# A change to a kernel

A Trainium2 kernel in raw Bass. Each change is traced through the code before it is run; then its result is given, and at the end why.

## The inputs

From the reference program:

~~~python
kernel_name = 'mk_cond_resid_d4_seqx_r2_0bb943'
~~~

The reference program's inputs, by name, type and shape:

~~~text
x: float32 [8, 512, 512]
fside_BxSxS_0: float32 [8, 512, 512]
itok_B_18_1004: int32 [8]
itok_B_0_5: int32 [8]
itok_B_0_8: int32 [8]
itok_B_0_3: int32 [8]
L0_cond_Wq: float32 [512, 512]
L0_cond_bq: float32 [512]
L0_cond_Wk: float32 [512, 512]
L0_cond_bk: float32 [512]
L0_cond_Wv: float32 [512, 512]
L0_cond_bv: float32 [512]
L0_cond_Wo: float32 [512, 512]
L0_cond_bo: float32 [512]
L0_cond_b_prev: float32 [1, 1, 512]
L0_cond_b_self: float32 [1, 1, 512]
L1_cond_braak_embed: float32 [6, 512]
L2_cond_W1: float32 [10, 512, 128]
L2_cond_b1: float32 [10, 128]
L2_cond_W2: float32 [10, 128, 512]
L2_cond_b2: float32 [10, 512]
L2_cond_gamma: float32 [10, 512]
L2_cond_beta: float32 [10, 512]
L3_cond_lora_A: float32 [4, 16, 512]
L3_cond_lora_B: float32 [4, 512, 16]
L3_cond_lang_embed: float32 [4, 512]
~~~

## The kernel

This version passes the check below. Parts that the changes do not touch are left out, as marked.

~~~python
from contextlib import ExitStack
import numpy as np
import concourse.bass as bass
from concourse import mybir
F32 = mybir.dt.float32
F16 = mybir.dt.float16
I32 = mybir.dt.int32
ALU = mybir.AluOpType
ACT = mybir.ActivationFunctionType
AX_X = mybir.AxisListType.X
B, S, D = 8, 512, 512
H, DH = 16, 32
P = 128
NT = S // P
ND = D // P
NG, NJ = H // 4, 4
NSTEP = NG * NT
STAGES, LANGS, A, RLANGS, RANK = 6, 10, 128, 4, 16
SCALE = 1.0 / float(DH) ** 0.5
EPS = 1e-5
WS = 64.0
BIG = 32768.0
def as_pair(value):
    half = np.array([value, value], np.float16)
    return float(half.view(np.float32)[0])
BIG_PAIR, ONE_PAIR = as_pair(BIG), as_pair(1.0)
RS = 1024.0
PS = 1024.0
MASK_ROW = 3 * DH
SHIFT_ROW = MASK_ROW + 1
DMAS_PER_STACK = 3 * NJ * 16
LOW_ROW = 32
LR = 32
NROWS = LOW_ROW + H
def parts(step):
    return [("PART", n, step) for n in range(PARTS - 1)] + [step]
def order_mid(tail, head):
    adapters = []
    if tail:
# ... lines 40 to 52 left out
    for kind in ("VS", "V"):
# ... lines 54 to 62 left out
    for i, step in enumerate(slots):
# ... lines 64 to 76 left out
        if step[0] in ("K", "Q"):
# ... lines 78 to 83 left out
    return out + [a for a in adapters if a] + ([] if sums else [("SROW",)])
OPEN = (32, 26, 26, 26)
F16_AFTER = 12
PARTS = 6
WEIGHTS_AT = (("K", 0), ("Q", 1), ("K", 2))
NORMS_AT = (5, 7, 8, 9)
NEWTON = 15
NORM_PIECES = 6
ORDER_L1 = ([("WOP", 1), ("WOP", 2), ("WO", 0), ("WO", 1), ("WOP", 3), ("X1T", 0), ("X1T", 1), ("WO", 2),
             ("WO", 3), ("S1", 0), ("X1T", 2), ("S1", 1), ("X1T", 3), ("P1T", 0), ("S1", 2),
             ("P1T", 1), ("PV1", 0), ("S1", 3), ("P1T", 2), ("PV1", 1), ("P1T", 3), ("PV1", 2), ("PV1", 3)])
def home_banks():
    home = {}
    n = m = 0
    for step in order_mid(False, True):
        if step[0] in ("Q", "K", "KS", "VS", "V"):
            home[step] = n % 2
            n += 1
        elif step[0] == "SMAX":
            home[step] = (4, 6)[m // 2 % 2]
            m += 1
    home.update({("MROW",): 4, ("SROW",): 6, ("PREPB",): 2, ("PREPA",): 3})
    for g in range(NG):
        home.update({("SELF", g): 3, ("NORMS", g): 2, ("SELFW", g): 3, ("PV", g): g % 2})
        home.update({("ST", g, k, u): (4, 6)[u] for k in range(NT) for u in range(2)})
    for t in range(NT):
        home.update({("WO", t): (4, 6)[t // 2], ("X1T", t): t % 2, ("P1T", t): t % 2, ("S1", t): 2 + t % 2,
                     ("PV1", t): (4, 6)[t % 2], ("NIN", t): (4, 6)[t % 2], ("IN", NT + t): 2 + t % 2})
        home.update({(kind, t): 2 for kind in ("X2T", "HID", "ADP", "X3T", "LOW", "LORA")})
    return home
def order_attention():
    order = []
    for g in range(NG):
        for k in range(NT):
            order += [("ST", g, k, 0), ("ST", g, k, 1)]
        order += [("PV", g), ("NORMS", g), ("SELFW", g)]
    return order + [("PREPB",), ("PREPA",)]
ADAPTER_BANKS = (2, 3, 0, 1)
def order_last():
    norm = {t: [("NORM", t, n) for n in range(NORM_PIECES)] for t in (0, 2)}
    cut = ORDER_L1.index(("PV1", 1)) + 1
    return (ORDER_L1[:cut]
            + [("X2T", 0), ("P1T", 3), ("HID", 0), ("X2T", 1), ("PV1", 2), ("ADP", 0), ("HID", 1), ("SQ", 0),
               ("PV1", 3), ("ADP", 1), ("SQ", 1), ("X2T", 2)] + norm[0]
            + [("HID", 2), ("X2T", 3), ("SCALE", 0), ("HID", 3), ("X3T", 0), ("SCALE", 1), ("ADP", 2), ("LOW", 0),
               ("X3T", 1), ("SQ", 2), ("ADP", 3), ("LOW", 1), ("SQ", 3)] + norm[2]
            + [("LORA", 0), ("LORA", 1), ("SCALE", 2), ("X3T", 2), ("SCALE", 3), ("LOW", 2), ("X3T", 3),
               ("LORA", 2), ("LOW", 3), ("LORA", 3)])
ADAPTER_STEPS = set(order_mid(True, False))
def plan_banks():
    home = home_banks()
    where, count = {}, {k: int(k == 2) for k in (0, 1, 2, 3, 4, 6)}
    def give(step, b, k=None):
        if step in home:
            k = home[step] if k is None else k
            where[step, b] = (k, count[k])
            count[k] += 1
    for n in range(NT):
        give(("NIN", n), -1)
    for step in order_mid(False, True):
        give(step, 0)
    for i in range(B):
        for step in order_attention():
# ... lines 147 to 156 left out
HOME, WHERE = plan_banks()
def build_program(nc, x, f, len_, stage_, lang_, rlang_, Wq, bq, Wk, bk, Wv, bv, Wo, bo, b_prev, b_self,
                  embed, W1, b1, W2, b2, gamma, beta, lora_A, lora_B, lang_embed, out):
    ctx = ExitStack()
    with ctx:
        def sb(name, shape, dt=F32):
            return ctx.enter_context(nc.sbuf_tensor(name, shape, dt))
        def sem(name):
            return ctx.enter_context(nc.semaphore(name))
# ... lines 166 to 179 left out
        xT = sb("xT", [P, 2, ND, S], F16)
        fT = sb("fT", [P, 2, ND, S], F16)
# ... lines 182 to 185 left out
        KQ = sb("KQ", [P, NJ, NG, 2, S], F16)
        V = sb("V", [P, NT, D])
# ... lines 188 to 191 left out
        big = sb("big", [P, 2, NJ, S])
# ... lines 193 to 196 left out
        p1_both = sb("p1_both", [P, 2, 2, S])
# ... lines 198 to 211 left out
        smallb = sb("smallb", [P, ND, RANK])
        smallb4 = sb("smallb4", [P, ND, ND, LR])
        erow = sb("erow", [NT, P])
        lowB = sb("lowB", [P, D])
        idx = sb("idx", [1, 4 * B], I32)
        lens_i = sb("lens_i", [B, 1], I32)
        lens_f = sb("lens_f", [B, 1])
        aT = xT
        t1, t2 = y[:, 0, :], y[:, 1, :]
        p1 = p1_both[:, 0]
        p1T = p1_both[:, 1].bitcast(F16).rearrange("p a (h k n) -> p a h k n", h=2, k=NT)
        self2 = p1_both[0:H, 0]
        shift = p1_both[0:H, 1, 0, 0:S // 2].bitcast(F16)
        spread = p1_both[:].rearrange("p a b n -> p (a b) n")
        norms = q1[0:H]
        head_rows32 = t2[0:NROWS, :].rearrange("p (g n) -> p g n", g=NG)
        W_ORDER = (1, 0, 2, 3)
        x2T, xb, x3T, junk = big[:, 0, 0:2], big[:, 0, 2:4], big[:, 1, 0:2], big[:, 1, 2:4]
        stage32 = [big[:, n].rearrange("p a n -> p (a n)").rearrange("p (a n) -> p a n", a=ND) for n in range(2)]
        stage32 += [x1, V]
        kpos = t1[0:B, :]
        mask16 = vsT[0:B, 0, 0:S // 2].bitcast(F16)
        mask_dram = nc.dram_tensor("mask_rows", (B, S), F16, kind="Internal").ap()
        lone = {k: ctx.enter_context(nc.psum_tensor(f"bank{k}", [P, 512], F32)) for k in range(4)}
        pair = {k: ctx.enter_context(nc.psum_tensor(f"banks{k}", [P, 2, 512], F32)) for k in (4, 6)}
        full = {k: sem(f"full{k}") for k in (0, 1, 2, 3, 4, 6)}
        free = {k: sem(f"free{k}") for k in (0, 1, 2, 3, 4, 6)}
        def place(step, b):
            return WHERE[step, b] if (step, b) in WHERE else (HOME[step], None)
        def bank(step, b=0):
            k = place(step, b)[0]
            return lone[k] if k < 4 else pair[k]
        def tile_of(step, b):
            view = bank(step, b)
            return view[:, 0, :] if len(view.shape) == 3 else view[:, :]
        def wait_free(eng, step, b):
            k, c = place(step, b)
            eng.wait_ge(free[k], c)
        def wait_half_free(eng, step, b):
            k, c = place(step, b)
            eng.wait_ge(free[k], c - 1)
        def wait_full(eng, step, b):
            k, c = place(step, b)
            eng.wait_ge(full[k], c + 1)
        def wait_read(eng, step, b):
            k, c = place(step, b)
            eng.wait_ge(free[k], c + 1)
        def done(step, b=0):
            return full[place(step, b)[0]]
        def read(step, b=0):
            return free[place(step, b)[0]]
        vec_in = sem("vec_in")
# ... lines 264 to 267 left out
        W_HALVES = 2
# ... lines 269 to 285 left out
        x_lo = sem("x_lo")
        xt_in = sem("xt_in")
        ft_in = sem("ft_in")
        f_hi = sem("f_hi")
        f_lo = sem("f_lo")
# ... lines 291 to 296 left out
        MAXIMA = H * NT
# ... lines 298 to 311 left out
        emb_in = sem("emb_in")
        par_in = sem("par_in")
        x_bo = sem("x_bo")
        q1_done = sem("q1_done")
        q1_hi = sem("q1_hi")
        max1 = sem("max1")
        sum1 = sem("sum1")
        rec1 = sem("rec1")
        p1_hi = sem("p1_hi")
        xb_done = sem("xb_done")
        xg_done = sem("xg_done")
        mean_done = sem("mean_done")
        sq_done = sem("sq_done")
        newton = sem("newton")
        normed = sem("normed")
        scaled = sem("scaled")
        x3_done = sem("x3_done")
        stored = sem("stored")
        def wait_used(eng, n, i):
            g, k = divmod(n, NT)
            if k == NT - 1:
                wait_full(eng, ("PV", g), i)
            else:
                eng.wait_ge(pv_done, i * NG * (NT - 1) + g * (NT - 1) + k + 1)
        in_loop = nc.Block()
        block = ctx.enter_context(in_loop)
        def hi_lo(eng, out_ap, left, right, first=True, last=True, part=None):
            pairs = [(l[lh], r[rh]) for l, r in zip(left, right) for lh, rh in ((0, 0), (1, 0), (0, 1))]
            each = len(pairs) // PARTS
            at = range(len(pairs)) if part is None else range(part * each, (part + 1) * each)
            for n in at:
                mm = eng.matmul(out_ap, pairs[n][0], pairs[n][1], start=(first and n == 0),
                                stop=(last and n == len(pairs) - 1))
            return mm
        @block.gpsimd
        def _(eng):
# ... lines 348 to 368 left out
            def split(high, low, src, high_done, count, low_done):
                eng.tensor_tensor(high, src, ones[:, 0:1].to_broadcast([P, S]), ALU.mult).then_inc(high_done, 1)
                eng.wait_ge(high_done, count)
                eng.tensor_tensor(low, src, high, ALU.subtract).then_inc(low_done, 1)
            def mid(tail, head, i, order=None):
                b = i + 1 if tail else i
                for step in order or order_mid(tail, head):
                    if step[0] == "F16":
                        n = step[1]
                        wait_full(eng, ("IN", NT + n), b)
                        split(split16[:, 0, n, 0, :], split16[:, 0, n, 1, :], tiles_in[:, n, :], f_hi, n + 1, f_lo)
                    elif step[0] == "HALF":
                        g, k = step[2], int(step[1] == "K")
                        wait_read(eng, step[1:], b)
                        if g >= 2:
                            eng.wait_ge(stacked[g - 2], b * DMAS_PER_STACK + DMAS_PER_STACK)
                        elif tail:
                            eng.wait_ge(stacked[NG - 2 + g], i * DMAS_PER_STACK + DMAS_PER_STACK)
                        hi = 0 if k else 2
                        split(half[:, g % 2, hi, :], half[:, g % 2, hi + 1, :], qk32[:, 2 if k else g % 2, :],
                              qk_hi, b * 2 * NG + 2 * g + 2 - k, qk_lo)
                    elif step[0] == "X2T":
                        t = step[1]
                        if t >= 2:
                            wait_read(eng, ("ADP", t - 2), i)
                        else:
                            wait_used(eng, NSTEP - 1, i)
                        if t == 0:
                            eng.wait_ge(par_in, i * 96 + 96)
                        wait_read(eng, ("PV1", t), i)
                        eng.tensor_tensor(xb[:, t % 2, :], x1[:, t, :], b2r[:, :], ALU.add).then_inc(xb_done, 1)
                    elif step[0] == "NORM" and step[2] == 0:
                        for t in (step[1], step[1] + 1):
                            wait_full(eng, ("X2T", t), i)
                            eng.wait_ge(xb_done, i * NT + t + 1)
                            eng.tensor_tensor(x1[:, t, :], x1[:, t, :], br[:, :], ALU.add).then_inc(xg_done, 1)
                    elif step[0] == "SCALE":
                        t = step[1]
                        eng.wait_ge(normed, i * NT + t + 1)
                        eng.tensor_tensor(y[:, t % 2, :], y[:, t % 2, :], gr[:, :], ALU.mult).then_inc(scaled, 1)
                        eng.wait_ge(scaled, i * NT + t + 1)
                        eng.wait_ge(xg_done, i * NT + t + 1)
                        eng.tensor_tensor(x1[:, t, :], y[:, t % 2, :], x1[:, t, :], ALU.add).then_inc(x3_done, 1)
            def split_x(i):
                b = i + 1
                if i >= 1:
                    wait_full(eng, ("PV1", NT - 1), i - 1)
                for n in range(NT):
                    eng.wait_ge(tile_in[n], b * 32 + 16)
                    split(split16[:, b % 2, n, 0, :], split16[:, b % 2, n, 1, :], tiles_in[:, n, :],
                          x_hi, i * NT + n + 1, x_lo)
            def split_f(i):
                b = i + 1
                for n in range(NT):
                    if n == 0:
                        eng.wait_ge(xt_in, i * NT * 16 + NT * 16)
                    eng.wait_ge(tile_in[n], b * 32 + 32)
                    split(split16[:, b % 2, n, 0, :], split16[:, b % 2, n, 1, :], tiles_in[:, n, :],
                          f_hi, b * NT + n + 1, f_lo)
            def add_bo(i):
                eng.wait_ge(x_in, i * 16 + 16)
                for t in range(NT):
                    eng.tensor_tensor(x1[:, t, :], x1[:, t, :], bo_rows[:, :], ALU.add).then_inc(x_bo, 1)
# ... lines 432 to 441 left out
        def _(eng):
            def load_weight(n):
                w = (Wk, Wq, Wv, Wo)[n]
                eng.dma_start(stage32[n][:, :, :], w.rearrange("(t p) n -> p t n", p=P)).then_inc(w_in[n], 16)
            def load_tile(n, b):
                src = x if n < NT else f
                t = n % NT
                if isinstance(b, int):
                    rows = src[b, t * P:(t + 1) * P, :]
                else:
                    rows = src[bass.ds(b, 1), t * P:(t + 1) * P, :].rearrange("a p n -> (a p) n")
                eng.dma_start(tiles_in[:, t, :], rows).then_inc(tile_in[t], 16)
            def whole(src, b):
                if isinstance(b, int):
                    return src[b].rearrange("(t p) n -> p t n", p=P)
                return src[bass.ds(b, 1), :, :].rearrange("a (t p) n -> p (a t) n", p=P)
            def mid(tail, head, i, order=None):
                b = i + 1 if tail else i
                for step in order or order_mid(tail, head):
                    if step[0] == "HALF":
                        g, k = step[2], int(step[1] == "K")
                        if g == 0 and k:
                            row = mask_dram[bass.ds(b, 1), :] if tail else mask_dram[b:b + 1, :]
                            if tail:
                                wait_full(eng, ("ST", NG - 1, NT - 1, 1), i)
                            else:
                                eng.wait_ge(stack_rows, 2)
                            eng.dma_start(KQ[MASK_ROW:MASK_ROW + 1, :, :, 0, :].rearrange("o j g n -> o (j g) n"),
                                          row.to_broadcast([H, S]).rearrange("(o h) n -> o h n", o=1)
                                          ).then_inc(mask_in, 16)
                        if not k:
                            eng.wait_ge(qk_lo, b * 2 * NG + 2 * g + 2)
                            for r, parts in enumerate((slice(0, 3, 2), slice(1, 3), slice(0, 4, 3))):
                                for j in range(NJ):
                                    eng.dma_start(KQ[r * DH:(r + 1) * DH, j, g, :, :],
                                                  half[j * DH:(j + 1) * DH, g % 2, parts, :]
                                                  ).then_inc(stacked[g], 16)
                    elif step[0] == "MROW":
                        wait_read(eng, step, b)
                        eng.dma_start(KQ[SHIFT_ROW:SHIFT_ROW + 1, :, :, 1, :].rearrange("o j g n -> o (j g) n"),
                                      shift[:, :]).then_inc(shift_in, 16)
                    elif step[0] == "LORA":
                        t = step[1]
                        wait_read(eng, step, i)
                        if isinstance(i, int):
                            dst = out[i, t * P:(t + 1) * P, :]
                        else:
                            dst = out[bass.ds(i, 1), t * P:(t + 1) * P, :].rearrange("a p n -> (a p) n")
                        eng.dma_start(dst, x1[:, t, :]).then_inc(stored, 16)
            def params(i):
                stage = eng.value_load(idx[0:1, bass.ds(i, 1)], min_val=0, max_val=STAGES - 1)
                lang = eng.value_load(idx[0:1, bass.ds(i + B, 1)], min_val=0, max_val=LANGS - 1)
                rlang = eng.value_load(idx[0:1, bass.ds(i + 2 * B, 1)], min_val=0, max_val=RLANGS - 1)
                eng.wait_ge(norms_done, i + 1)
                eng.dma_start(x1[:, :, :], whole(x, i)).then_inc(x_in, 16)
                eng.dma_start(erow[:, :], embed[bass.ds(stage, 1), :].rearrange("a (t p) -> (a t) p", p=P)
                              ).then_inc(prep_in, 16)
                eng.dma_start(small[0:RANK, :], lora_A[bass.ds(rlang, 1), :, :].rearrange("a r n -> (a r) n")
                              ).then_inc(prep_in, 16)
                eng.dma_start(smallb[:, :, :], lora_B[bass.ds(rlang, 1), :, :].rearrange("a (t p) r -> p (a t) r", p=P)
                              ).then_inc(prep_in, 16)
                eng.dma_start(w1[:, :, :], W1[bass.ds(lang, 1), :, :].rearrange("a (t p) n -> p (a t) n", p=P)
                              ).then_inc(par_in, 16)
                eng.dma_start(w2[:, :], W2[bass.ds(lang, 1), :, :].rearrange("a p n -> (a p) n")).then_inc(par_in, 16)
                eng.dma_start(b1c[:, :], b1[bass.ds(lang, 1), :].rearrange("a (p o) -> (a p) o", o=1)
                              ).then_inc(par_in, 16)
                for dst, src in ((b2r, b2), (gr, gamma), (br, beta)):
                    eng.dma_start(dst[:, :], src[bass.ds(lang, 1), :].to_broadcast([P, D])).then_inc(par_in, 16)
            def language_row(i):
                rlang = eng.value_load(idx[0:1, bass.ds(i + 2 * B, 1)], min_val=0, max_val=RLANGS - 1)
                wait_read(eng, ("PREPB",), i)
                eng.dma_start(lowB[RANK:RANK + 1, :], lang_embed[bass.ds(rlang, 1), :]).then_inc(emb_in, 16)
            def load_f(i):
                for n in range(NT):
                    if i < 0:
                        wait_full(eng, ("NIN", n), i)
                    else:
                        eng.wait_ge(x_lo, i * NT + n + 1)
                    load_tile(n + NT, i + 1)
            def turn(big_t, n, b, landed):
                eng.dma_start_transpose(big_t[:, :, :, n * P:(n + 1) * P].rearrange("p h d n -> p (h d) n"),
                                        split16[:, b % 2, n, :, :].rearrange("p h n -> p (h n)")).then_inc(landed, 16)
            def turn_tiles(i):
                b = i + 1
                wait_full(eng, ("WO", NT - 1), i)
                for n in range(NT):
                    eng.wait_ge(x_lo, i * NT + n + 1)
                    turn(xT, n, b, xt_in)
                wait_full(eng, ("S1", NT - 1), i)
                for n in range(NT):
                    eng.wait_ge(f_lo, b * NT + n + 1)
                    turn(fT, n, b, ft_in)
            def prefetch(i):
                for t in range(NT):
                    eng.wait_ge(f_lo, i * NT + t + 1)
                    load_tile(t, i + 1)
            for t in range(NT):
                load_tile(t, 0)
            load_weight(0)
            load_f(-1)
            load_weight(1)
# ... lines 543 to 546 left out
                load_weight(n)
            eng.wait_ge(mask_out, 16)
            eng.wait_ge(idx_in, 48)
            mid(False, True, 0)
            for i in range(B - 1):
                params(i)
                prefetch(i)
                language_row(i)
                load_f(i)
                turn_tiles(i)
                mid(True, True, i)
            params(B - 1)
            language_row(B - 1)
            mid(True, False, B - 1, [step for step in order_last() if step in ADAPTER_STEPS])
            eng.wait_ge(stored, B * NT * 16)
        @block.scalar
        def _(eng):
            def weight_high(n):
                eng.wait_ge(w_in[n], 16)
                for d in range(0, ND, ND // W_HALVES):
                    at = slice(d, d + ND // W_HALVES)
                    eng.activation(w_hi[:, W_ORDER[n], at, :], stage32[n][:, at, :], ACT.Copy, scale=WS
                                   ).then_inc(w_hi_done, 1)
            def take_high(step, b, big_t):
                n = step[1] % NT
                wait_full(eng, step, b)
                eng.activation(big_t[:, 0, :, n * P:(n + 1) * P], tile_of(step, b).rearrange("p (t n) -> p t n", t=ND),
                               ACT.Copy).then_inc(in_hi, 1)
            def mid(tail, head, i, order=None):
                b = i + 1 if tail else i
                for step in order or order_mid(tail, head):
# ... lines 578 to 580 left out
                    elif kind in ("Q", "K"):
# ... lines 582 to 595 left out
                        eng.activation(qk32[:, 2 if k else g % 2, :], bank(step, b)[:, :], ACT.Identity,
                                       bias=(bias_k if k else bias_q)[:, g:g + 1],
                                       scale=1.0 / WS if k else SCALE / WS).then_inc(read(step, b), 1)
                        if not tail and step in WEIGHTS_AT:
                            weight_high(WEIGHTS_AT.index(step) + 1)
                    elif kind == "VS":
                        wait_full(eng, step, b)
                        eng.activation(vsT[:, step[1], :], bank(step, i)[:, :], ACT.Copy, scale=1.0 / WS
                                       ).then_inc(read(step, i), 1)
                    elif kind == "V":
                        wait_full(eng, step, b)
                        eng.activation(V[:, step[1], :], bank(step, i)[:, :], ACT.Copy, scale=1.0 / WS
                                       ).then_inc(read(step, i), 1)
                    elif kind == "SMAX":
                        _, g, u, v = step
# ... lines 611 to 613 left out
                        eng.activation(bank(step, i)[:, v, :], bank(step, i)[:, v, :], ACT.Exp, bias=nmx[:, t, h:h + 1],
                                       accum_out=esum[:, t, h:h + 1]).then_inc(read(step, i), 1)
                    elif kind == "NEG":
                        wait_full(eng, ("SELF", NG - 1), b)
                        if tail:
                            eng.wait_ge(norms_done, b)
                        for t in range(NT):
                            op = eng.activation(self2[:, 0, t * P:(t + 1) * P], lone[3][t * DH:t * DH + H, 0:P],
                                                ACT.Copy, scale=-1.0)
                        op.then_inc(read(("SELF", 0)), NG)
                    elif kind == "SROW":
                        eng.wait_ge(self_diff, b * 2 + 2)
                        eng.activation(self2[:, :, :], self2[:, :, :], ACT.Exp).then_inc(self_exp, 1)
                    elif kind == "X2T":
                        t = step[1]
                        wait_full(eng, step, i)
                        eng.activation(x2T[:, t % 2, :], bank(step, i)[:, :], ACT.Copy).then_inc(read(step, i), 1)
                    elif kind == "HID":
                        t = step[1]
# ... lines 633 to 635 left out
                        eng.activation(hT[:, t % 2, :], bank(step, i)[:, 0:P], ACT.Relu, bias=b1c[:, :]
                                       ).then_inc(read(step, i), 1)
                    elif kind == "SQ":
                        t = step[1]
# ... lines 640 to 642 left out
                    elif kind == "LOW":
                        t = step[1]
                        wait_full(eng, step, i)
                        eng.activation(lowT[:, t % 2, :], bank(step, i)[:, 0:P], ACT.Identity,
                                       bias=ident[:, RANK:RANK + 1]
                                       ).then_inc(read(step, i), 1)
            def attention(i):
                wait_free(eng, ("NORMS", 0), i)
                for n in range(NSTEP):
# ... lines 652 to 654 left out
                    for u in range(2):
                        step = ("ST", g, k, u)
                        wait_full(eng, step, i)
                        eng.activation(big[:, n % 2, 2 * u:2 * u + 2, :], bank(step)[:, :, :], ACT.Exp
                                       ).then_inc(read(step), 1)
                wait_full(eng, ("PREPB",), i)
                eng.activation(lowB[:, :], lone[2][:, :], ACT.Copy).then_inc(read(("PREPB",)), 1)
                wait_full(eng, ("PREPA",), i)
                eng.activation(ecol[:, :], lone[3][:, 0:NT + ND * LR], ACT.Copy).then_inc(read(("PREPA",)), 1)
            def layer1(i, head, order=ORDER_L1):
                for step in order:
                    kind = step[0]
                    t = step[-1]
                    if kind == "X1T":
                        wait_full(eng, step, i)
                        eng.activation(q1T[:, t % 2, 0, :, :], bank(step, i)[:, :].rearrange("p (t n) -> p t n", t=ND),
                                       ACT.Copy).then_inc(q1_hi, 1)
                    elif kind == "WO":
                        wait_read(eng, ("PREPA",), i)
                        wait_read(eng, step, i)
                        if t >= 2:
                            wait_full(eng, ("X1T", t - 2), i)
                        eng.activation(q1[:, t % 2, :], x1[:, t, :], ACT.Identity, bias=ecol[:, t:t + 1]
                                       ).then_inc(q1_done, 1)
                    elif kind == "S1":
                        eng.wait_ge(max1, i * NT + t + 1)
                        if t >= 2:
                            wait_full(eng, ("P1T", t - 2), i)
                        eng.activation(p1[:, t % 2, :], bank(step, i)[:, :], ACT.Exp, bias=nmax[:, t % 2:t % 2 + 1],
                                       accum_out=rsum[:, t % 2:t % 2 + 1]).then_inc(read(step, i), 1)
                    elif kind == "P1T":
                        wait_full(eng, step, i)
                        if t >= 2:
                            wait_full(eng, ("PV1", t - 2), i)
                        eng.activation(p1T[:, t % 2, 0, :, :], bank(step, i)[:, :].rearrange("p (t n) -> p t n", t=NT),
                                       ACT.Copy, scale=PS).then_inc(p1_hi, 1)
            for n, v in enumerate((bq, bk, bv, b_self, b_prev)):
                flat = v if len(v.shape) == 1 else v.rearrange("a c n -> (a c n)")
                eng.dma_start(vecs[4 * n:4 * n + 4, :], flat.rearrange("(t p) -> t p", p=P)).then_inc(vec_in, 16)
            eng.dma_start(lens_i[:, :], len_.rearrange("(n a) -> n a", a=1)).then_inc(len_in, 16)
            for n, v in enumerate((stage_, lang_, rlang_)):
                eng.dma_start(idx[:, n * B:(n + 1) * B], v.rearrange("(a n) -> a n", a=1)).then_inc(idx_in, 16)
            for n in range(NT):
                take_high(("NIN", n), -1, xT)
            weight_high(0)
# ... lines 700 to 711 left out
        def _(eng):
# ... lines 713 to 720 left out
            def vectors16():
                both = cols[:, 12:20].rearrange("p (v d) -> p d v", v=2)
                eng.wait_ge(free[2], 1)
                eng.tensor_copy(vec16[:, :, 0, :], both).then_inc(vec_hi, 1)
                eng.wait_ge(vec_hi, 1)
                eng.tensor_tensor(vec16[:, :, 1, :], both, vec16[:, :, 0, :], ALU.subtract).then_inc(vec_lo, 1)
            eng.wait_ge(full[2], 1)
            eng.tensor_copy(cols[:, :], lone[2][:, 0:20]).then_inc(free[2], 1)
            vectors16()
            def mask_and_rows():
                eng.wait_ge(len_in, 16)
                eng.tensor_copy(lens_f[:, :], lens_i[:, :]).then_inc(len_cast, 1)
                eng.wait_ge(len_cast, 1)
                eng.wait_ge(sel_ready, 2 + 2 * NG)
                eng.tensor_scalar(mask16, kpos, lens_f[:, 0:1], -BIG, ALU.is_ge, ALU.mult).then_inc(mask_made, 1)
                eng.tensor_copy(head_rows[:, :, :], head_rows32[:, :, :]).then_inc(rows_ready, 1)
            def weight_low(n):
                for m in range(W_HALVES):
                    at = slice(m * ND // W_HALVES, (m + 1) * ND // W_HALVES)
                    eng.wait_ge(w_hi_done, W_HALVES * n + m + 1)
                    eng.scalar_tensor_tensor(out=w_lo[:, W_ORDER[n], at, :], in0=stage32[n][:, at, :], scalar=WS,
                                             in1=w_hi[:, W_ORDER[n], at, :], op0=ALU.mult, op1=ALU.subtract
                                             ).then_inc(w_lo_done, 1)
            sums = prod[:, 0:4 * NG].rearrange("p (n g) -> p n g", n=4)
            def halves(n):
                return pair[4 + 2 * n][:, 0, 0:2 * (2 - n) * NG].rearrange("p (g h v) -> p h v g", g=NG, h=2)
            def biases_k():
                of = halves(0)
                eng.wait_ge(bias_full, 1)
                eng.scalar_tensor_tensor(out=sums[:, 0, :], in0=of[:, 0, 1, :], scalar=1.0 / WS, in1=cols[:, 4:8],
                                         op0=ALU.mult, op1=ALU.add).then_inc(sums_done, 1)
                eng.scalar_tensor_tensor(out=sums[:, 1, :], in0=cols[:, 4:8], scalar=WS, in1=of[:, 0, 0, :],
                                         op0=ALU.mult, op1=ALU.add).then_inc(sums_done, 1)
                eng.wait_ge(sums_done, 2)
                eng.scalar_tensor_tensor(out=bias_k[:, :], in0=of[:, 1, 1, :], scalar=1.0 / WS, in1=sums[:, 0, :],
                                         op0=ALU.mult, op1=ALU.add).then_inc(bias_done, 1)
                eng.tensor_tensor(bias_ks[:, :], of[:, 1, 0, :], sums[:, 1, :], ALU.add).then_inc(bias_done, 1)
            def biases_q():
                of = halves(1)
                eng.wait_ge(bias_full, 2)
                eng.scalar_tensor_tensor(out=sums[:, 2, :], in0=of[:, 0, 0, :], scalar=1.0 / WS, in1=cols[:, 0:4],
                                         op0=ALU.mult, op1=ALU.add).then_inc(sums_done, 1)
                eng.wait_ge(sums_done, 3)
                eng.scalar_tensor_tensor(out=sums[:, 3, :], in0=of[:, 1, 0, :], scalar=1.0 / WS, in1=sums[:, 2, :],
                                         op0=ALU.mult, op1=ALU.add).then_inc(sums_done, 1)
                eng.wait_ge(sums_done, 4)
                eng.tensor_scalar(bias_q[:, :], sums[:, 3, :], SCALE, None, ALU.mult).then_inc(bias_done, 1)
            def take_low(step, b, big_t, high_count):
                n = step[1] % NT
                at = slice(n * P, (n + 1) * P)
                eng.wait_ge(in_hi, high_count)
                eng.tensor_tensor(big_t[:, 1, :, at], tile_of(step, b).rearrange("p (t n) -> p t n", t=ND),
                                  big_t[:, 0, :, at], ALU.subtract).then_inc(read(step), 1)
            def add_values(step, i):
                t = step[1]
                eng.wait_ge(rec1, i * NT + t + 1)
                wait_full(eng, step, i)
                eng.wait_ge(q1_done, i * NT + t + 1)
                eng.scalar_tensor_tensor(out=x1[:, t, :], in0=tile_of(step, i), scalar=rrec[:, t:t + 1],
                                         in1=x1[:, t, :], op0=ALU.mult, op1=ALU.add).then_inc(read(step, i), 1)
# ... lines 781 to 810 left out
            def mid(tail, head, i, order=None):
                b = i + 1 if tail else i
                for step in order or order_mid(tail, head):
# ... lines 814 to 894 left out
                    elif kind == "LORA":
                        t = step[1]
                        wait_full(eng, step, i)
                        eng.tensor_tensor(x1[:, t, :], bank(step, i)[:, :], x1[:, t, :], ALU.add
                                          ).then_inc(read(step, i), 1)
            def take_norms(g, i):
                wait_full(eng, ("NORMS", g), i)
                eng.tensor_copy(spread[:, g, :], lone[2][:, :]).then_inc(read(("NORMS", g)), 1)
                wait_full(eng, ("SELFW", g), i)
                wait_read(eng, ("VS", g), i)
                eng.tensor_tensor(vsT[:, g, :], lone[3][:, :], vsT[:, g, :], ALU.mult
                                  ).then_inc(read(("SELFW", g)), 1)
            def finish_group(g, i):
                wait_full(eng, ("PV", g), i)
                wait_read(eng, ("NORMS", g), i)
                eng.tensor_tensor(t1[:, :], bank(("PV", g))[:, :], spread[:, g, :], ALU.mult
                                  ).then_inc(read(("PV", g)), 1)
                wait_read(eng, ("PV", g), i)
                wait_read(eng, ("SELFW", g), i)
# ... lines 914 to 917 left out
                eng.scalar_tensor_tensor(out=aT[:, 1, g, :], in0=t2[:, :], scalar=cols[:, 8 + g:9 + g],
                                         in1=aT[:, 0, g, :], op0=ALU.add, op1=ALU.subtract).then_inc(att_lo, 1)
            def attention(i):
                eng.wait_ge(prep_in, i * 48 + 48)
                for c in range(ND):
                    eng.tensor_copy(smallb4[:, :, c, 0:RANK], smallb[:, :, :]).then_inc(copied, 1)
                take_norms(0, i)
                finish_group(0, i)
                for g in range(1, NG):
                    take_norms(g, i)
                for g in range(1, NG):
                    finish_group(g, i)
            def layer1(i, head, order=ORDER_L1):
                for step in order:
                    kind, t = step[0], step[-1]
                    if kind == "WO":
                        eng.wait_ge(x_bo, i * NT + t + 1)
                        wait_full(eng, step, i)
                        eng.scalar_tensor_tensor(out=x1[:, t, :], in0=bank(step, i)[:, t % 2, :], scalar=1.0 / WS,
                                                 in1=x1[:, t, :], op0=ALU.mult, op1=ALU.add
                                                 ).then_inc(read(step, i), 1)
                    elif kind == "X1T":
                        eng.wait_ge(q1_hi, i * NT + t + 1)
                        eng.tensor_tensor(q1T[:, t % 2, 1, :, :], bank(step, i)[:, :].rearrange("p (t n) -> p t n", t=ND),
                                          q1T[:, t % 2, 0, :, :], ALU.subtract).then_inc(read(step, i), 1)
                    elif kind == "S1":
                        wait_full(eng, step, i)
                        if t >= 2:
                            wait_read(eng, ("S1", t - 2), i)
                        eng.tensor_reduce(nmax[:, t % 2:t % 2 + 1], bank(step, i)[:, :], AX_X, ALU.max,
                                          negate=True).then_inc(max1, 1)
                    elif kind == "P1T":
                        wait_read(eng, ("S1", t), i)
                        eng.tensor_scalar(rrec[:, t:t + 1], rsum[:, t % 2:t % 2 + 1], PS, None, ALU.mult
                                          ).then_inc(sum1, 1)
                        eng.wait_ge(sum1, i * NT + t + 1)
                        eng.reciprocal(rrec[:, t:t + 1], rrec[:, t:t + 1]).then_inc(rec1, 1)
                        eng.wait_ge(p1_hi, i * NT + t + 1)
                        eng.scalar_tensor_tensor(out=p1T[:, t % 2, 1, :, :],
                                                 in0=bank(step, i)[:, :].rearrange("p (t n) -> p t n", t=NT), scalar=PS,
                                                 in1=p1T[:, t % 2, 0, :, :], op0=ALU.mult, op1=ALU.subtract
                                                 ).then_inc(read(step, i), 1)
                    elif kind == "PV1":
                        add_values(step, i)
            for n in range(NT):
                take_low(("NIN", n), -1, xT, n + 1)
            weight_low(0)
            mid(False, True, 0)
            for i in range(B - 1):
                attention(i)
                layer1(i, True)
# ... lines 969 to 976 left out
        def _(eng):
# ... lines 978 to 993 left out
            def weights(w, d, n):
                at = slice(n * P, (n + 1) * P)
                return w_hi[:, w, d, at], w_lo[:, w, d, at]
            def transpose4(step, src, b):
                for d in range(4):
                    mm = eng.transpose(tile_of(step, b)[:, d * P:(d + 1) * P], src[:, d * P:(d + 1) * P], ident[:, :])
                mm.then_inc(done(step, b), 1)
            def weigh_values(step, i):
                t = step[1]
                if t == 0:
                    eng.wait_ge(f_lo, i * NT + NT)
                wait_read(eng, ("P1T", t), i)
                wait_free(eng, step, i)
                hi_lo(eng, tile_of(step, i), [(p1T[:, t % 2, 0, k, :], p1T[:, t % 2, 1, k, :]) for k in range(NT)],
                      [(split16[:, i % 2, k, 0, :], split16[:, i % 2, k, 1, :]) for k in range(NT)]).then_inc(done(step, i), 1)
            def project(step, part, b, first=False):
                kind, g = step
                if part == 0:
                    if first and step == ("VS", 0):
                        eng.wait_ge(w_lo_done, 4 * W_HALVES)
                    if first and step == ("K", 0):
                        eng.wait_ge(vec_lo, 1)
                        eng.wait_ge(w_lo_done, W_HALVES)
                    if first and step == ("Q", 0):
                        eng.wait_ge(w_lo_done, 2 * W_HALVES)
                        vector_cols(1)
                    if step == ("K", 0):
                        if first:
                            wait_read(eng, ("NIN", NT - 2), -1)
                            wait_read(eng, ("NIN", NT - 1), -1)
                        else:
                            eng.wait_ge(xt_in, b * NT * 16)
                    if step == ("Q", 0):
                        if first:
                            wait_read(eng, ("IN", 2 * NT - 2), b)
                            wait_read(eng, ("IN", 2 * NT - 1), b)
                        else:
                            eng.wait_ge(ft_in, b * NT * 16)
                    wait_free(eng, step, b)
                if kind == "V":
                    at = slice(g * P, (g + 1) * P)
                    left = [(xT[:, 0, d, at], xT[:, 1, d, at]) for d in range(ND)]
                    right = [(w_hi[:, 2, d, :], w_lo[:, 2, d, :]) for d in range(ND)]
                else:
                    src = xT if kind == "K" else fT
                    left = [weights({"Q": 0, "K": 1, "KS": 1, "VS": 2}[kind], d, g) for d in range(ND)]
                    right = [(src[:, 0, d, :], src[:, 1, d, :]) for d in range(ND)]
                return hi_lo(eng, bank(step, b)[:, :], left, right, part=part)
            def mid(tail, head, i, order=None):
                b = i + 1 if tail else i
                for step in order or order_mid(tail, head):
# ... lines 1045 to 1135 left out
            def scores(n, i):
                g, k = divmod(n, NT)
                for u in range(2):
                    step = ("ST", g, k, u)
                    wait_free(eng, step, i)
                    for j in (2 * u, 2 * u + 1):
                        mm = eng.matmul(bank(step)[:, j % 2, :], KQ[0:SHIFT_ROW + 1, j, g, 0, k * P:(k + 1) * P],
                                        KQ[0:SHIFT_ROW + 1, j, g, 1, :], start=True, stop=True)
                    mm.then_inc(done(step), 1)
# ... lines 1145 to 1157 left out
            def spread_norms(g, i):
                if g == 0:
                    eng.wait_ge(norms_lo, i + 1)
                for n, name in enumerate(("NORMS", "SELFW")):
                    wait_free(eng, (name, g), i)
                    eng.matmul(lone[2 + n][:, :], head_rows[:, g, :], norms16[:, n, :], start=True, stop=True
                               ).then_inc(done((name, g)), 1)
# ... lines 1165 to 1190 left out
            def next_x(step, i):
                n = step[1]
                eng.wait_ge(tile_in[n], i * 32 + 48)
                wait_free(eng, step, i)
                transpose4(step, tiles_in[:, n, :], i)
            def layer1(i, head, order=ORDER_L1):
                for step in order:
                    kind, t = step[0], step[-1]
                    if kind == "WOP":
                        at = slice(t * P, (t + 1) * P)
                        if t == 0:
                            eng.wait_ge(att_lo, i * NG + NG - 1)
                        wait_free(eng, ("WO", t - t % 2), i)
                        hi_lo(eng, bank(("WO", t))[:, t % 2, :],
                              [(aT[:, 0, g, at], aT[:, 1, g, at]) for g in range(NG - 1)],
                              [(w_hi[:, 3, g, :], w_lo[:, 3, g, :]) for g in range(NG - 1)], last=False)
                    elif kind == "WO":
# ... lines 1208 to 1210 left out
                        hi_lo(eng, bank(step, i)[:, t % 2, :], [(aT[:, 0, g, at], aT[:, 1, g, at])],
                              [(w_hi[:, 3, g, :], w_lo[:, 3, g, :])], first=False).then_inc(done(step, i), 1)
                    elif kind == "X1T":
                        eng.wait_ge(q1_done, i * NT + t + 1)
                        wait_free(eng, step, i)
                        transpose4(step, q1[:, t % 2, :], i)
                    elif kind == "S1":
                        wait_read(eng, ("X1T", t), i)
                        wait_free(eng, step, i)
                        hi_lo(eng, bank(step, i)[:, :],
                              [(q1T[:, t % 2, 0, d, :], q1T[:, t % 2, 1, d, :]) for d in range(ND)],
                              [(fT[:, 0, d, :], fT[:, 1, d, :]) for d in range(ND)]).then_inc(done(step, i), 1)
                    elif kind == "P1T":
                        wait_read(eng, ("S1", t), i)
                        wait_free(eng, step, i)
                        transpose4(step, p1[:, t % 2, :], i)
                    elif kind == "PV1":
                        weigh_values(step, i)
            eng.wait_ge(free[2], 1)
            for n in range(NT):
                next_x(("NIN", n), -1)
            mid(False, True, 0)
            for i in range(B - 1):
                attention(i)
                layer1(i, True)
# ... lines 1236 to 1242 left out
_INS = ['x', 'fside_BxSxS_0', 'itok_B_18_1004', 'itok_B_0_5', 'itok_B_0_8', 'itok_B_0_3',
# ... lines 1244 to 1247 left out
_OUTS = [((B, S, D), 'float32')]
def kernel(**inputs):
# ... lines 1250 to 1255 left out
    for name in _INS:
        a = _np.ascontiguousarray(inputs[name])
        arrays[f"in_{name}_dram"] = a
        args.append(nc.dram_tensor(f"in_{name}_dram", a.shape, _mybir.dt.from_np(a.dtype), kind="ExternalInput").ap())
    for n, (shape, dtype) in enumerate(_OUTS):
        dt = _mybir.dt.from_np(_np.dtype(dtype))
        args.append(nc.dram_tensor(f"out_{n}_dram", shape, dt, kind="ExternalOutput").ap())
# ... lines 1263 to 1267 left out
~~~

## The check

Each version is built for the chip and then run in the instruction-level simulator with its race detector on. The run must end, and the outputs must be finite and agree with the reference within bounds. A version can fail by a data race, a semaphore race, a deadlock, NaN or inf, wrong values, a read of memory that it has not written, or a refusal by the build. The simulator fills memory that was never written with NaN and refuses most reads of bytes that still belong to an earlier tile. The race detector takes semaphore waits and drains, with what follows from them, as order. Queue order serves between TensorE's matmuls and transposes, except in the row-tile case below; on another engine it does not order a compute instruction's write after an earlier compute instruction's read, whatever the distance. It also counts as data races, when nothing orders them, two engines on one PSUM bank and 32-partition quadrant, reads included; two matmuls from different row tiles of one tiling mode into one bank and quadrant; and two Pool instructions in which different Q7 cores both read or both write the same 16 partitions, the cores being counted from each operand's start partition. A wait on an engine's compute instruction covers its earlier compute instructions. Most reads of SBUF or PSUM bytes last written under another tensor's name are refused, padding included.

## Change 1, to the kernel above

~~~diff
--- before.py
+++ after.py
@@ -90,8 +90,8 @@
 NEWTON = 15
 NORM_PIECES = 6
 ORDER_L1 = ([("WOP", 1), ("WOP", 2), ("WO", 0), ("WO", 1), ("WOP", 3), ("X1T", 0), ("X1T", 1), ("WO", 2),
-             ("WO", 3), ("S1", 0), ("X1T", 2), ("S1", 1), ("X1T", 3), ("P1T", 0), ("S1", 2),
-             ("P1T", 1), ("PV1", 0), ("S1", 3), ("P1T", 2), ("PV1", 1), ("P1T", 3), ("PV1", 2), ("PV1", 3)])
+             ("WO", 3), ("S1", 0), ("X1T", 2), ("P1T", 0), ("S1", 1), ("X1T", 3), ("P1T", 1), ("S1", 2), ("P1T", 2),
+             ("S1", 3), ("P1T", 3), ("PV1", 0), ("PV1", 1), ("PV1", 2), ("PV1", 3)])
 def home_banks():
     home = {}
     n = m = 0
@@ -107,7 +107,7 @@
         home.update({("SELF", g): 3, ("NORMS", g): 2, ("SELFW", g): 3, ("PV", g): g % 2})
         home.update({("ST", g, k, u): (4, 6)[u] for k in range(NT) for u in range(2)})
     for t in range(NT):
-        home.update({("WO", t): (4, 6)[t // 2], ("X1T", t): t % 2, ("P1T", t): t % 2, ("S1", t): 2 + t % 2,
+        home.update({("WO", t): (4, 6)[t // 2], ("X1T", t): t % 2, ("S1", t): 2 + t % 2,
                      ("PV1", t): (4, 6)[t % 2], ("NIN", t): (4, 6)[t % 2], ("IN", NT + t): 2 + t % 2})
         home.update({(kind, t): 2 for kind in ("X2T", "HID", "ADP", "X3T", "LOW", "LORA")})
     return home
@@ -123,7 +123,7 @@
     norm = {t: [("NORM", t, n) for n in range(NORM_PIECES)] for t in (0, 2)}
     cut = ORDER_L1.index(("PV1", 1)) + 1
     return (ORDER_L1[:cut]
-            + [("X2T", 0), ("P1T", 3), ("HID", 0), ("X2T", 1), ("PV1", 2), ("ADP", 0), ("HID", 1), ("SQ", 0),
+            + [("X2T", 0), ("HID", 0), ("X2T", 1), ("PV1", 2), ("ADP", 0), ("HID", 1), ("SQ", 0),
                ("PV1", 3), ("ADP", 1), ("SQ", 1), ("X2T", 2)] + norm[0]
             + [("HID", 2), ("X2T", 3), ("SCALE", 0), ("HID", 3), ("X3T", 0), ("SCALE", 1), ("ADP", 2), ("LOW", 0),
                ("X3T", 1), ("SQ", 2), ("ADP", 3), ("LOW", 1), ("SQ", 3)] + norm[2]
@@ -218,8 +218,8 @@
         lens_f = sb("lens_f", [B, 1])
         aT = xT
         t1, t2 = y[:, 0, :], y[:, 1, :]
-        p1 = p1_both[:, 0]
-        p1T = p1_both[:, 1].bitcast(F16).rearrange("p a (h k n) -> p a h k n", h=2, k=NT)
+        p1, p16 = big[:, 1, 0:2], big[:, 1, 2:4].bitcast(F16)
+        p1T = p1_both[:].rearrange("p a b n -> p (a b) n").bitcast(F16).rearrange("p t (h k n) -> p t h k n", h=2, k=NT)
         self2 = p1_both[0:H, 0]
         shift = p1_both[0:H, 1, 0, 0:S // 2].bitcast(F16)
         spread = p1_both[:].rearrange("p a b n -> p (a b) n")
@@ -318,6 +318,8 @@
         sum1 = sem("sum1")
         rec1 = sem("rec1")
         p1_hi = sem("p1_hi")
+        p1_lo = sem("p1_lo")
+        p1t_in = sem("p1t_in")
         xb_done = sem("xb_done")
         xg_done = sem("xg_done")
         mean_done = sem("mean_done")
@@ -521,16 +523,26 @@
             def turn(big_t, n, b, landed):
                 eng.dma_start_transpose(big_t[:, :, :, n * P:(n + 1) * P].rearrange("p h d n -> p (h d) n"),
                                         split16[:, b % 2, n, :, :].rearrange("p h n -> p (h n)")).then_inc(landed, 16)
-            def turn_tiles(i):
+            def turn_tiles(i, head):
                 b = i + 1
-                wait_full(eng, ("WO", NT - 1), i)
-                for n in range(NT):
-                    eng.wait_ge(x_lo, i * NT + n + 1)
-                    turn(xT, n, b, xt_in)
-                wait_full(eng, ("S1", NT - 1), i)
-                for n in range(NT):
-                    eng.wait_ge(f_lo, b * NT + n + 1)
-                    turn(fT, n, b, ft_in)
+                if head:
+                    wait_full(eng, ("WO", NT - 1), i)
+                    for n in range(NT):
+                        eng.wait_ge(x_lo, i * NT + n + 1)
+                        turn(xT, n, b, xt_in)
+                for t in range(NT):
+                    if head and t == NT - 1:
+                        wait_full(eng, ("S1", NT - 1), i)
+                        for n in range(2):
+                            eng.wait_ge(f_lo, b * NT + n + 1)
+                            turn(fT, n, b, ft_in)
+                    eng.wait_ge(p1_lo, i * NT + t + 1)
+                    eng.dma_start_transpose(p1T[:, t, :, :, :].rearrange("p h k n -> p (h k) n"), p16[:, t % 2, :]
+                                            ).then_inc(p1t_in, 16)
+                if head:
+                    for n in range(2, NT):
+                        eng.wait_ge(f_lo, b * NT + n + 1)
+                        turn(fT, n, b, ft_in)
             def prefetch(i):
                 for t in range(NT):
                     eng.wait_ge(f_lo, i * NT + t + 1)
@@ -553,10 +565,11 @@
                 prefetch(i)
                 language_row(i)
                 load_f(i)
-                turn_tiles(i)
+                turn_tiles(i, True)
                 mid(True, True, i)
             params(B - 1)
             language_row(B - 1)
+            turn_tiles(B - 1, False)
             mid(True, False, B - 1, [step for step in order_last() if step in ADAPTER_STEPS])
             eng.wait_ge(stored, B * NT * 16)
         @block.scalar
@@ -679,15 +692,14 @@
                     elif kind == "S1":
                         eng.wait_ge(max1, i * NT + t + 1)
                         if t >= 2:
-                            wait_full(eng, ("P1T", t - 2), i)
+                            eng.wait_ge(p1_lo, i * NT + t - 1)
                         eng.activation(p1[:, t % 2, :], bank(step, i)[:, :], ACT.Exp, bias=nmax[:, t % 2:t % 2 + 1],
                                        accum_out=rsum[:, t % 2:t % 2 + 1]).then_inc(read(step, i), 1)
                     elif kind == "P1T":
-                        wait_full(eng, step, i)
+                        wait_read(eng, ("S1", t), i)
                         if t >= 2:
-                            wait_full(eng, ("PV1", t - 2), i)
-                        eng.activation(p1T[:, t % 2, 0, :, :], bank(step, i)[:, :].rearrange("p (t n) -> p t n", t=NT),
-                                       ACT.Copy, scale=PS).then_inc(p1_hi, 1)
+                            eng.wait_ge(p1t_in, (i * NT + t - 1) * 16)
+                        eng.activation(p16[:, t % 2, 0:S], p1[:, t % 2, :], ACT.Copy, scale=PS).then_inc(p1_hi, 1)
             for n, v in enumerate((bq, bk, bv, b_self, b_prev)):
                 flat = v if len(v.shape) == 1 else v.rearrange("a c n -> (a c n)")
                 eng.dma_start(vecs[4 * n:4 * n + 4, :], flat.rearrange("(t p) -> t p", p=P)).then_inc(vec_in, 16)
@@ -953,10 +965,9 @@
                         eng.wait_ge(sum1, i * NT + t + 1)
                         eng.reciprocal(rrec[:, t:t + 1], rrec[:, t:t + 1]).then_inc(rec1, 1)
                         eng.wait_ge(p1_hi, i * NT + t + 1)
-                        eng.scalar_tensor_tensor(out=p1T[:, t % 2, 1, :, :],
-                                                 in0=bank(step, i)[:, :].rearrange("p (t n) -> p t n", t=NT), scalar=PS,
-                                                 in1=p1T[:, t % 2, 0, :, :], op0=ALU.mult, op1=ALU.subtract
-                                                 ).then_inc(read(step, i), 1)
+                        eng.scalar_tensor_tensor(out=p16[:, t % 2, S:2 * S], in0=p1[:, t % 2, :], scalar=PS,
+                                                 in1=p16[:, t % 2, 0:S], op0=ALU.mult, op1=ALU.subtract
+                                                 ).then_inc(p1_lo, 1)
                     elif kind == "PV1":
                         add_values(step, i)
             for n in range(NT):
@@ -1002,9 +1013,9 @@
                 t = step[1]
                 if t == 0:
                     eng.wait_ge(f_lo, i * NT + NT)
-                wait_read(eng, ("P1T", t), i)
+                eng.wait_ge(p1t_in, (i * NT + t + 1) * 16)
                 wait_free(eng, step, i)
-                hi_lo(eng, tile_of(step, i), [(p1T[:, t % 2, 0, k, :], p1T[:, t % 2, 1, k, :]) for k in range(NT)],
+                hi_lo(eng, tile_of(step, i), [(p1T[:, t, 0, k, :], p1T[:, t, 1, k, :]) for k in range(NT)],
                       [(split16[:, i % 2, k, 0, :], split16[:, i % 2, k, 1, :]) for k in range(NT)]).then_inc(done(step, i), 1)
             def project(step, part, b, first=False):
                 kind, g = step
@@ -1220,10 +1231,6 @@
                         hi_lo(eng, bank(step, i)[:, :],
                               [(q1T[:, t % 2, 0, d, :], q1T[:, t % 2, 1, d, :]) for d in range(ND)],
                               [(fT[:, 0, d, :], fT[:, 1, d, :]) for d in range(ND)]).then_inc(done(step, i), 1)
-                    elif kind == "P1T":
-                        wait_read(eng, ("S1", t), i)
-                        wait_free(eng, step, i)
-                        transpose4(step, p1[:, t % 2, :], i)
                     elif kind == "PV1":
                         weigh_values(step, i)
             eng.wait_ge(free[2], 1)
~~~

### Trace

1. The diff, hunk by hunk.
- `ORDER_L1`: P1T and PV1 steps move, and all PV1 come last.
- `home_banks`: `("P1T", t)` loses its bank 0/1.
- `order_last`: the late `("P1T", 3)` goes.
- Views: `p1` becomes `big[:, 1, 0:2]`, `p16` becomes `big[:, 1, 2:4]` as fp16, and `p1T` covers all of `p1_both` with four slots.
- New semaphores: `p1_lo`, `p1t_in`.
- `turn_tiles(i, head)`: four transposing DMAs from `p16` to `p1T` on the sync queue, all on `p1t_in`, with the fT turns split 2 + 2. A headless call is added for batch B-1.
- ScalarE S1 and P1T: waits on `p1_lo` and `p1t_in`. The high half goes to `p16`.
- VectorE P1T: the low half goes to `p16`, incrementing `p1_lo`.
- TensorE: the P1T block is removed. `weigh_values` waits for `p1t_in` and reads slot t.

2. Shapes. `p1_both` is [128, 2, 2, 512] fp32. Viewed as [128, 4, 512] and bitcast it gives 1024 fp16 per slot, which is h=2, k=4, n=128. `p16[:, t % 2, :]` is [128, 1024] fp16, high half 0:512 and low half 512:1024. The destination `p (h k) n` is [128, 8, 128], with block h*4+k, the same form as `turn`. The Trainium skill (DMA page) asks for an HWDGE issuer, an SBUF destination, a 2-byte dtype and a partition count that is a multiple of 16; all hold. The subtraction has fp32 and fp16 SBUF inputs starting at partition 0, which is legal. No allocation grows.

3. Do `p1` and `p16` collide with attention's use of `big[:, 1]`? The last reader is the PV matmul of n=15. ScalarE S1 0 waits for `max1`, which VectorE raises after full S1 0, and that TensorE step follows PV in order. P1T 0 on ScalarE comes later still. Closed by `eng.wait_ge(max1, i * NT + t + 1)`.

4. Reuse of `p1` slot 0 at t=2. ScalarE P1T 0 read it, then VectorE read it. S1 2 waits `p1_lo >= 4i+1`; that VectorE instruction itself waited on `p1_hi >= 4i+1`, so both reads are covered. `rsum[:, 0]` was read by an earlier VectorE instruction, covered by the same wait. For t=3 the value is 4i+2, and slot 1 holds likewise.

5. Reuse of `p1_both`. `spread` is read by VectorE in `finish_group`, before `p1_lo` 4i+1 on the same engine, so the first DMA's `eng.wait_ge(p1_lo, i * NT + t + 1)` covers those reads. `self2` is later rewritten in NEG after `wait_full(eng, ("SELF", NG - 1), b)`. TensorE issues that after layer1 and completes matmuls in order, so the PV1 reads of slots 0 and 1 are finished. The `shift` writer in MROW is left out.

6. Junk writes over `p16`. `order_last` places ADP 0 after PV1 2 and ADP 1 after PV1 3. A TensorE completion of ADP therefore follows the `p1t_in` waits for those slots. The SQ waits are left out; the order shown is consistent with them depending on ADP.

7. Deadlock. Sync at batch i: wait WO 3, four xT turns, then p1 DMAs 0, 1 and 2, then wait S1 3 and `f_lo >= 4(i+1)+2`, two fT turns, and p1 DMA 3. Pool's `split_f` needs `xt_in` at 64(i+1), which was issued earlier on sync, and f tiles that `load_f` issued earlier. ScalarE P1T 2 needs DMA 0, and P1T 3 needs DMA 1; both are issued before sync waits for S1 3. S1 3 on TensorE needs bank 3 freed by S1 1, before P1T 3. No cycle appears. At batch 7, `turn_tiles(B - 1, False)` issues the same four.

8. Banks. `give` ignores a step without a home, so P1T takes no count and no engine calls `wait_free`, `wait_full` or `wait_read` on P1T any longer. S1 counts remain on banks 2 and 3. Part of `plan_banks` is left out.

9. What does each `p1t_in` wait prove? Batch 0 puts +16 from each of DMAs 0 to 3 on one semaphore. DMA 0 issues at `p1_lo >= 1` and DMA 1 at `p1_lo >= 2`. Is DMA 1 held until DMA 0 has landed? Sync has no wait on `p1t_in`. ScalarE P1T 1 has t=1, so `if t >= 2` skips its wait, and VectorE P1T 1 waits only for `sum1` and `p1_hi`. Nothing orders the completion of DMA 0 before the issue of DMA 1.

10. ScalarE P1T 2 waits `p1t_in >= (0 + 2 - 1) * 16 = 16`. Both DMAs may be in flight, so DMA 1's increments can supply part of the 16 while DMA 0 still reads `p16[:, 0]`. TensorE PV1 0 also waits for 16, before reading `p1T[:, 0]`. PV1 1 waits for 32 with DMA 2 possibly issued: P1T 2 waited only for 16, and DMA 2 follows `p1_lo >= 3`. The middle trip i=3 gives 16*13 = 208 for PV1 0, with the same overlap.

11. Could queue order save it? The DMA page of the Trainium skill says that completion is not FIFO per issuing engine, that a DMA's increments arrive from up to 16 engines, and that two DMAs in flight on one semaphore can satisfy the wait for the first one early. It calls for one semaphore per in-flight slot. So issue order on sync does not close this.

12. Comparison with the other shared counts. `xt_in` and `ft_in` are waited for only at the full `NT * 16` multiple, where every in-flight DMA must have finished. Tile loads, whose completions are awaited individually, use separate `tile_in[t]`. `stacked[g]` is waited for at its full 192. The new partial waits are of a different kind.

13. Is the last wait sound? PV1 3 waits for 64(i+1), a full total. It comes after the partial waits and does not protect them.

14. Weighing. Shapes close, and buffer reuse and progress show no fault on printed lines. The open fault is `p1t_in`: partial thresholds over up to four overlapping transposes, first met at batch 0 by ScalarE's wait for 16 at P1T 2 or TensorE's at PV1 0. As memory, the same flaw would also appear as a race on `p16` or `p1T`, but the ambiguous wait comes first. The forecast is a semaphore race, with some room for a detector that treats one queue's DMAs as ordered.

Verdict before the run: it fails with a semaphore race (chance of passing: 23 in 100).

### Result

The version failed with a semaphore race.

~~~text
SemaphoreRace: SP (I-1249) increments semaphore 178:p1t_in from 16 to 32 and is not ordered after PE (I-9457)'s wait for it >= 16, which can be met by SP (I-1247) (incremented it to 16) and also by this update: on hardware the wait may pass after either.
~~~

## Trying a fix

Steps 9 and 10 found it: the wait of PE (I-9457) for `p1t_in` >= 16 is PV1 0's; SP's I-1247 and I-1249 are DMAs 0 and 1, the latter raising 16 to 32. Each tile needs its own count, for ScalarE's reuse wait too.

~~~diff
--- before.py
+++ after.py
@@ -320,5 +320,5 @@
         p1_hi = sem("p1_hi")
         p1_lo = sem("p1_lo")
-        p1t_in = sem("p1t_in")
+        p1t_in = [sem(f"p1t_in{t}") for t in range(NT)]
         xb_done = sem("xb_done")
         xg_done = sem("xg_done")
@@ -539,5 +539,5 @@
                     eng.wait_ge(p1_lo, i * NT + t + 1)
                     eng.dma_start_transpose(p1T[:, t, :, :, :].rearrange("p h k n -> p (h k) n"), p16[:, t % 2, :]
-                                            ).then_inc(p1t_in, 16)
+                                            ).then_inc(p1t_in[t], 16)
                 if head:
                     for n in range(2, NT):
@@ -699,5 +699,5 @@
                         wait_read(eng, ("S1", t), i)
                         if t >= 2:
-                            eng.wait_ge(p1t_in, (i * NT + t - 1) * 16)
+                            eng.wait_ge(p1t_in[t - 2], i * 16 + 16)
                         eng.activation(p16[:, t % 2, 0:S], p1[:, t % 2, :], ACT.Copy, scale=PS).then_inc(p1_hi, 1)
             for n, v in enumerate((bq, bk, bv, b_self, b_prev)):
@@ -1014,5 +1014,5 @@
                 if t == 0:
                     eng.wait_ge(f_lo, i * NT + NT)
-                eng.wait_ge(p1t_in, (i * NT + t + 1) * 16)
+                eng.wait_ge(p1t_in[t], i * 16 + 16)
                 wait_free(eng, step, i)
                 hi_lo(eng, tile_of(step, i), [(p1T[:, t, 0, k, :], p1T[:, t, 1, k, :]) for k in range(NT)],
~~~

Each semaphore now gains 16 once per batch. The next batch's DMA on it follows `p1_lo`, hence S1 of that batch, which TensorE issues after its PV1 wait; ScalarE's wait also precedes that. Three semaphores are added, and 178 was the failing number, so 256 should suffice. The remaining risk is a fault hidden until now, likely around the left-out SQ or MROW waits on reused bytes. Passing is likelier than not. Chance of passing: 84 in 100.

The patched version passed the check.

The run confirms that one semaphore per tile closes the race; the patched version was not run on a chip. It cures the fault, adds no wait and gives up no overlap.

"Each tile needs its own count" is false. By the waits in the code two semaphores by `t % 2` would also do, since DMA 2 follows ScalarE's wait for DMA 0 and DMA 3 its wait for DMA 1; no run tested that.

## Why change 1 failed

The rule: for a wait for at least a count of DMA increments, an increment that it did not count must be ordered after the wait or after the increments that it counted. The message applies it, and the Trainium skill's DMA page asks for one semaphore per in-flight slot. Before the change TensorE transposed `p1` through PSUM under the banks' `full` and `free` counts.

A chip could be harmed: `PV1 0` could read stale `p1T[:, 0]`.

The trace in hindsight. The forecast was right, by the real cause. Steps 9 to 11 decided it.

Step 9 is false in "VectorE P1T 1 waits only for `sum1` and `p1_hi`": it also does `wait_read(eng, ("S1", t), i)`. That wait concerns the exp output, so the finding stands.

The recounted 16, 32, 208, 192 and 64(i+1) agree with the code.

Step 14 left open whether ScalarE or TensorE meets it first; the message names PE. The patched version settles the doubts on buffer reuse, banks and progress under the checker. Steps 5, 6 and 8 rested partly on left-out lines of `mid` and `plan_banks`.

To carry over. When a change adds DMAs that are awaited one at a time on one semaphore, check for each partial threshold whether every later DMA's increment is ordered after that wait, or after the landing of the DMAs that the wait counts. A DMA ordered after neither needs a separate semaphore, or one of those two orders added, or a wait for the full total in place of the partial one.
